# A change to a kernel

A Trainium2 kernel in raw Bass. Each change is traced through the code before it is run; then its result is given, and at the end why.

## The inputs

The reference program's inputs, by name, type and shape:

~~~text
x: float32 [32, 128, 128]
ctx_1024: float32 [32, 128, 128]
mask_BxS2_bf1: bool [32, 128]
mask_BxS_ik0: int32 [32, 128]
L0_xattn_Wq: float32 [128, 128]
L0_xattn_bq: float32 [128]
L0_xattn_Wk: float32 [128, 128]
L0_xattn_bk: float32 [128]
L0_xattn_Wv: float32 [128, 128]
L0_xattn_bv: float32 [128]
L0_xattn_Wo: float32 [128, 128]
L0_xattn_bo: float32 [128]
L0_ffn_w_gate: float32 [128, 8]
L0_ffn_w1: float32 [8, 128, 512]
L0_ffn_w2: float32 [8, 512, 128]
L1_xattn_Wq: float32 [128, 1024]
L1_xattn_Wkv: float32 [128, 2048]
L1_xattn_Wout: float32 [1024, 128]
L1_xattn_bout: float32 [128]
L1_ffn_w1: float32 [128, 512]
L1_ffn_b1: float32 [512]
L1_ffn_w2: float32 [512, 128]
L1_ffn_b2: float32 [128]
~~~

## The kernel

This version passes the check below. Parts that the changes do not touch are left out, as marked.

~~~python
import concourse.bass as bass
from concourse import mybir
from contextlib import ExitStack
FP32 = mybir.dt.float32
FP32R = mybir.dt.float32r
BF16 = mybir.dt.bfloat16
U8 = mybir.dt.uint8
U32 = mybir.dt.uint32
I32 = mybir.dt.int32
ALU = mybir.AluOpType
ACT = mybir.ActivationFunctionType
AXX = mybir.AxisListType.X
NB = 32
P = 128
NH = 16
G = 4
NU = NH // G
DH0 = P // NH
DH1 = 64
INNER = NH * DH1
PAIRS = INNER // P
NE = 8
HC = 4
REPS = 4
TILE = 2 * P
REGION = NB * P + TILE
# ... lines 27 to 29 left out
FILL1 = 1e6
# ... lines 31 to 39 left out
def over_steps(engine, step, first, last, ahead, behind=2):
    loop_start = (behind + 1) // 2
    loop_end = (NB - 1 - ahead) // 2
    for n in range(first, 2 * loop_start):
        step(n, n % 2)
    with engine.Fori(loop_start, loop_end) as i:
        step(i * 2, 0)
        step(i * 2 + 1, 1)
    for n in range(2 * loop_end, last + 1):
        step(n, n % 2)
def exists(m):
    return not isinstance(m, int) or 0 <= m < NB
# ... lines 52 to 59 left out
def build(nc, x, ctx_in, mask_keys, mask_queries, wq0, bq0, wk0, bk0, wv0, bv0, wo0, bo0,
          gate_w, moe_w1, moe_w2, wq1, wkv1, wout1, bout1, ffn_w1, ffn_b1, ffn_w2, ffn_b2, out, c_dram, xs, ys):
    ctx = ExitStack()
    with ctx:
        def sb(name, shape, dt=FP32):
            return ctx.enter_context(nc.sbuf_tensor(name, shape, dt))
        def sem(name):
            return ctx.enter_context(nc.semaphore(name))
        ctx.enter_context(nc.allow_non_contiguous_dma(reason="small bias and weight layouts"))
        bank = [ctx.enter_context(nc.psum_tensor(f"bank{i}", [P, 512], FP32)) for i in range(8)]
        S_BANK, T_BANK = bank[0:2], bank[2:4]
        M_BANK, M2_BANK = bank[7], bank[5]
        ident = sb("ident", [P, P])
        ones3 = sb("ones3", [P, P], BF16)
        one1 = sb("one1", [1, 1])
        ones_row = sb("ones_row", [P, 512], BF16)
        expo = sb("expo", [P, 1])
        iota_e = sb("iota_e", [P, NE])
        iota_t = sb("iota_t", [P, NB - 1])
        region = sb("region", [P, NE])
        upper = sb("upper", [P, P], BF16)
        onesb = sb("onesb", [P, P], BF16)
        zero = sb("zero", [P, P])
        X = sb("X", [P, NB, P])
        nat0 = sb("nat0", [P, 4, P])
        wqkT = sb("wqkT", [P, 2, P])
        wv0T = sb("wv0T", [P, P])
        wo0T = sb("wo0T", [P, P])
        bqk = sb("bqk", [P, 2])
        patt = sb("patt", [1, P])
        pcol = sb("pcol", [P, 1])
        brow_f = sb("brow_f", [1, 5, 3, P])
        brow_b = sb("brow_b", [1, 4, 3, P], BF16)
        brow = sb("brow", [P, 4, P], BF16)
        mk_bc = sb("mk_bc", [P, NB * P], U8)
        mk3 = sb("mk3", [3, NB * P], U8)
        mk_rows = sb("mk_rows", [P, NB * P], BF16)
        mq_i = sb("mq_i", [NB, P], I32)
        mq_f = sb("mq_f", [NB, 3, P])
        mq_b = sb("mq_b", [NB, 3, P], BF16)
# ... lines 100 to 106 stand in the diff
        wout = sb("wout", [P, PAIRS, P])
        gw = sb("gw", [P, NE])
        w1 = sb("w1", [P, NE, HC * P])
        w2 = sb("w2", [P, NE, HC, P])
        f1 = sb("f1", [P, HC * P])
        f2 = sb("f2", [P, HC, P])
        fb1 = sb("fb1", [P, HC])
# ... lines 114 to 117 left out
        XN = sb("XN", [P, 2, P])
        CX = sb("CX", [P, 2, P])
        XCT = sb("XCT", [P, 2, 2, P])
        QF = sb("QF", [P, 2, NU, P])
        HF = sb("HF", [P, 2, NU, P])
        QS = sb("QS", [P, 2, NU, P], FP32R)
        QC, KC, PARTS = QF[:, 0, 0, :], QF[:, 1, 0, :], HF[:, 0, :, :]
# ... lines 125 to 130 stand in the diff
        RB = sb("RB", [P, P])
        nmx = sb("nmx", [P, 2, NH])
        den = sb("den", [P, 2, NH])
        rden = sb("rden", [P, 2, NH])
        PR = sb("PR", [P, NU, G * P])
        PT = sb("PT", [P, 2, G * P])
        XND = sb("XND", [P, P])
        XDT = sb("XDT", [P, P])
        H = sb("H", [P, 2, HC, P])
# ... lines 140 to 144 left out
        next_row = sb("next_row", [P, NE])
# ... lines 146 to 150 left out
        topv = sb("topv", [P, 2, NB])
        tope = sb("tope", [P, 2, NB])
        gap = sb("gap", [P, NB])
        egap = sb("egap", [P, NB])
# ... lines 155 to 161 stand in the diff
        XL, XT, YB = (PR[:, k, 0:TILE].rearrange("p (h s) -> p h s", h=2) for k in range(3))
# ... lines 163 to 169 stand in the diff
        c_ready, c_stored, c_loaded = (sem(s) for s in ("c_ready", "c_stored", "c_loaded"))
        parts_ready, out_stored = sem("parts_ready"), [sem("out_stored0"), sem("out_stored1")]
        def wait_apart(engine, *counts):
            counts = [(s, v if isinstance(v, int) else engine.to_reg(v)) for s, v in counts]
            engine.wait_ge(const_ready, 1)
            for s, v in counts:
                wait(engine, s, v)
        def names(prefix, words):
            return {w: sem(f"{prefix}_{w}") for w in words.split()}
        common = "stat var veps rstd xn ctx0 ctx1 tr xct "
        a = names("a", common + "kq v0 qc qh ql kc kh kl kw qw vc qs bd s mx e rd rb t pt0 pt1 pv oT rt oN o x")
        c = names("c", common + "v vc y yc s mx e rd nm t pt0 pt1 pv oT o x")
        rt = names("rt", "stat var veps rstd xn kept tr xct lg lgc top8 topi tope hot chosen cnt place next picked slots "
                         "placed sc0 sc1 zeroed tiles final gap egap")
# ... lines 184 to 187 left out
        x_v = x.rearrange("b s d -> s b d")
        flat_mask = mask_keys.rearrange("b s -> (b s)")
# ... lines 190 to 222 left out
        def scale_pool(pool, s, m, p, g):
            wait(pool, s["rd"], NU * m + g + 1)
            unit = PR[:, g, :].rearrange("p (j k) -> p j k", j=G)
            nc.gpsimd.tensor_tensor(unit, unit, rden[:, p, G * g:G * g + G].unsqueeze(2).broadcast_to([P, G, P]),
                                    ALU.mult).then_inc(s["nm"], 1)
        def diagonal(p):
            first = VZ[:, p, :, 0:DH0]
            (row, (step, count), inner) = first.ap
            return bass.AP(first.tensor, first.offset, [row, [step + DH0, count], inner])
        def scaled_units(n, p):
            return [(n - 1, 1 - p, NU - 1)] + [(n, p, g) for g in range(NU - 1)]
        def spread(m_parity, operand):
            base = 2 * 4 * P * m_parity + 4 * P * operand
            return ys[base:base + 4 * P, :]
        def slots(n, p):
            q = 1 - p
            return [((n, p, k), (n - 1, q, k + 2) if k < 2 else (n, p, k - 2), (n - 1, q, k + 1) if k < 3 else (n, p, 0))
# ... lines 240 to 263 stand in the diff
                        sp.dma_start(KBD[32 * j:32 * j + 32, 1 - p, :, j, :].bitcast(FP32), rows).then_inc(a["bd"], 16)
                    wait_apart(sp, (a["qw"], 32 * (m + 1)))
                    sp.dma_start(QS[:, 1 - p, :, :].bitcast(FP32),
# ... lines 267 to 272 stand in the diff
                    sp.dma_start(spread(p, 1).rearrange("(c o i) s -> c o i s", o=2, i=2),
                                 PARTS[:, 0:2, :].unsqueeze(1).broadcast_to([P, 2, 2, P])).then_inc(a["kw"], 16)
                    wait_apart(sp, (a["ql"], m + 1), (a["qs"], 16 * (m - 1)))
# ... lines 276 to 299 stand in the diff
                    row = nc.s_assert_within(t * TILE + shift, e * REGION, e * REGION + NB * P)
                    wait_apart(sp, (b["tr"], t))
                    sp.dma_start(XL, xs[bass.ds(row, TILE), :].rearrange("(p h) d -> p h d", h=2)).then_inc(b["xl"], 16)
            total = starts[NE]
            wait_apart(sp, (b["tr"], total))
            sp.dma_start(XL, xs[0:TILE, :].rearrange("(p h) d -> p h d", h=2)).then_inc(b["xl"], 16)
# ... lines 306 to 311 left out
                    sp.dma_start(out[n - 2], acc[:, p, :]).then_inc(out_stored[p], 16)
            over_steps(sp, step1, -2, NB + 1, 3)
            sp.wait_ge(out_stored[0], 8 * NB)
            sp.wait_ge(out_stored[1], 8 * NB)
# ... lines 316 to 347 stand in the diff
                    nc.gpsimd.tensor_copy(RB[:].rearrange("p (h d) -> p h d", h=NH),
                                          rden[:, 1 - p, :].unsqueeze(2).broadcast_to([P, NH, DH0])).then_inc(a["rb"], 1)
                if exists(n - 2):
# ... lines 351 to 359 stand in the diff
                    wait_apart(pool, (rt["xn"], n - 1), *([(rt[f"sc{p}"], 2 * loads(n - 4, p))] if exists(n - 4) else []))
                    nc.gpsimd.tensor_copy(XK[:, p, :], XND[:]).then_inc(rt["kept"], 1)
# ... lines 362 to 368 stand in the diff
            pool.wait_ge(rt["final"], 1)
            wait_apart(pool, (b["st"], total * 16))
            def step1(n, p):
                for k, (m, r, g) in enumerate(scaled_units(n, p)):
# ... lines 373 to 378 left out
                    if k == 2 and exists(n + 3):
                        g = n + 3
                        wait_apart(pool, (mix["done"], g - 1))
                        nc.gpsimd.tensor_copy(gidx[:, 1 - p, :].unsqueeze(2), slot[:, :, bass.ds(g, 1)]).then_inc(mix["idx"], 1)
                        wait_apart(pool, (mix["idx"], g + 1))
                        for i in range(2):
                            nc.gpsimd.indirect_dma_start(GY[:, 1 - p, i, :], None, ys,
                                                         bass.IndirectOffsetOnAxis(gidx[:, 1 - p, i:i + 1], 0)).then_inc(mix[f"g{1 - p}"], 16)
# ... lines 387 to 399 stand in the diff
                wait(act, free_sem, free_count)
                k = 2 if both else 1
                nc.scalar.activation(XCT[:, p, 0:k, :], M_BANK[:, 0:k * P].rearrange("p (k s) -> p k s", k=k),
                                     ACT.Copy).then_inc(s["xct"], 1)
            def exponentials(s, m, p, g):
                wait_apart(act, (s["mx"], NU * m + g + 1), (s["t"], NU * (m - 1) + g + 1))
                for j in range(G):
                    h = G * g + j
                    last = nc.scalar.activation(PR[:, g, j * P:(j + 1) * P], S_BANK[g % 2][:, j * P:(j + 1) * P], ACT.Exp,
                                                bias=nmx[:, p, h:h + 1], accum_out=den[:, p, h:h + 1])
                last.then_inc(s["e"], 1)
            def read_PT(s, m, g):
                act.wait_ge(s["t"], NU * m + g + 1)
                wait(act, s["pv"], NU * m + g - 1)
                nc.scalar.activation(PT[:, g % 2, :], T_BANK[g % 2][:], ACT.Copy).then_inc(s["pt1"], 1)
            def step0(n, p):
# ... lines 416 to 420 left out
                if exists(l):
                    act.wait_ge(a["qc"], l + 1)
                    wait(act, a["qw"], 32 * l)
                    nc.scalar.activation(PARTS[:, 2, :].bitcast(FP32R), QC, ACT.Copy).then_inc(a["qh"], 1)
# ... lines 425 to 428 left out
                if exists(n - 1):
                    act.wait_ge(a["pv"], NU * n)
                    wait(act, a["o"], n - 2)
                    nc.scalar.activation(OT0[:, q, :], bank[6][:, 0:P], ACT.Copy).then_inc(a["oT"], 1)
# ... lines 433 to 437 left out
                if exists(m):
                    act.wait_ge(a["v0"], m + 1)
                    wait(act, a["pv"], NU * (m - 1))
# ... lines 441 to 446 stand in the diff
            total = act.value_load(tile_start[0:1, NE:NE + 1], min_val=NE, max_val=MAX_TILES)
            with act.Fori(0, total) as t:
                for k in range(2):
# ... lines 450 to 452 left out
            def step1(n, p):
                q, m = 1 - p, n + 1
                def read_v(half):
                    act.wait_ge(c["v"], 2 * m + half + 1)
                    wait(act, c["pv"], NU * (m - 1))
                    nc.scalar.activation(V1[:, q, 8 * half:8 * half + 8, :], bank[4][:].rearrange("p (h d) -> p h d", h=8),
                                         ACT.Copy).then_inc(c["vc"], 1)
                def read_heads(half):
                    act.wait_ge(c["pv"], NU * (n - 1) + 2 * half + 2)
                    wait(act, c["o"], n - 2)
                    nc.scalar.activation(OT[:, q, 4 * half:4 * half + 4, :].rearrange("p c s -> p (c s)"), bank[5 + half][:],
                                         ACT.Copy).then_inc(c["oT"], 1)
# ... lines 465 to 486 left out
            over_steps(act, step1, -2, NB + 1, 3)
        @block.vector
        def _(dve):
            chain = [0]
            def link(ins):
# ... lines 492 to 532 stand in the diff
                                        AXX, ALU.max, negate=True).then_inc(s["mx"], 1)
            def sums_reciprocal(s, m, p, g):
                dve.wait_ge(s["e"], NU * m + g + 1)
                nc.vector.reciprocal(rden[:, p, G * g:G * g + G], den[:, p, G * g:G * g + G]).then_inc(s["rd"], 1)
            def read_PT(s, m, g):
                dve.wait_ge(s["t"], NU * m + g + 1)
                wait(dve, s["pv"], NU * m + g - 1)
# ... lines 540 to 545 stand in the diff
                    dve.wait_ge(a["e"], NU * n)
                    nc.vector.reciprocal(rden[:, q, :], den[:, q, :]).then_inc(a["rd"], 1)
                if exists(n - 1):
                    read_PT(a, n - 1, 2)
                if exists(n - 4):
                    dve.wait_ge(rt["cnt"], n - 3)
                    nc.vector.tensor_tensor(place[:], M_BANK[:, 0:NE], next_row[:], ALU.add).then_inc(rt["place"], 1)
                    wait(dve, rt["place"], n - 3)
                    nc.vector.tensor_tensor(next_row[:], M_BANK[:, NE:2 * NE], next_row[:], ALU.add).then_inc(rt["next"], 1)
                    nc.vector.tensor_tensor(picked[:], hot1[:], place[:].unsqueeze(1).broadcast_to([P, 2, NE]),
                                            ALU.mult).then_inc(rt["picked"], 1)
# ... lines 557 to 560 left out
                if exists(l):
                    dve.wait_ge(a["kq"], l + 1)
                    nc.vector.scalar_tensor_tensor(KC, bank[4][:, 0:P], bqk[:, 1:2], mk_bc[:, bass.ds(l * P, P)],
                                                   ALU.add, ALU.mult).then_inc(a["kc"], 1)
# ... lines 565 to 592 left out
                    nc.vector.tensor_copy(scat_idx[:, p, :].unsqueeze(2), slot_f[:, :, bass.ds(n - 4, 1)]).then_inc(rt["placed"], 1)
# ... lines 594 to 608 left out
                if exists(n - 3):
                    wait(dve, rt["hot"], n - 2)
                    wait(dve, rt["cnt"], n - 3)
                    nc.vector.tensor_tensor(chosen[:], hot1[:, 0, :], hot1[:, 1, :], ALU.add).then_inc(rt["chosen"], 1)
# ... lines 613 to 618 left out
                if exists(n - 1):
                    dve.wait_ge(a["oT"], n)
                    wait(dve, a["rt"], n)
                    nc.vector.tensor_tensor(OT0[:, q, :], OT0[:, q, :], M2_BANK[:, 2 * P:3 * P], ALU.mult).then_inc(a["oN"], 1)
                if exists(n + 3):
                    norm_dve_apply(dve, a, n + 3, q)
                if exists(n - 1):
                    dve.wait_ge(a["o"], n)
                    xrow = X[:, bass.ds(n - 1, 1), :].rearrange("p o d -> p (o d)")
                    nc.vector.tensor_tensor(xrow, M2_BANK[:, 0:P], xrow, ALU.add).then_inc(a["x"], 1)
            over_steps(dve, step0, -3, NB + 3, 3, 4)
            dve.wait_ge(rt["slots"], NB)
# ... lines 631 to 637 stand in the diff
            link(nc.vector.tensor_tensor(span, place[:].unsqueeze(2).broadcast_to([P, NE, NB - 1]),
                                         iota_t[:].unsqueeze(1).broadcast_to([P, NE, NB - 1]), ALU.is_gt))
            link(nc.vector.tensor_reduce(tiles[:, 0, 0:NE], span, AXX, ALU.add))
            link(nc.vector.memset(tiles[:, 1:3, :], 0.0))
            link(nc.vector.tensor_scalar(tiles[:, 1, 1:NE + 1], tiles[:, 0, 0:NE], 1.0, None, ALU.add))
            now, other, shift = 1, 2, 1
            while shift < NE + 1:
                nc.vector.tensor_copy(tiles[:, other, 0:shift], tiles[:, now, 0:shift])
                link(nc.vector.tensor_tensor(tiles[:, other, shift:], tiles[:, now, shift:], tiles[:, now, 0:NE + 1 - shift], ALU.add))
                now, other, shift = other, now, 2 * shift
            nc.vector.tensor_copy(tile_start[:], tiles[:, now, :])
            link(nc.vector.tensor_scalar(tiles[:, 3, :], tiles[:, now, :], float(TILE), None, ALU.mult))
            link(nc.vector.tensor_tensor(place[:], region[:], tiles[:, 3, 0:NE], ALU.subtract))
# ... lines 651 to 673 left out
            def step1(n, p):
# ... lines 675 to 720 left out
                if exists(n - 2):
                    dve.wait_ge(d["h"], n - 1)
                    wait(dve, d["y"], n - 2)
                    for k in range(HC):
                        last = nc.vector.tensor_scalar(H[:, 0, k, :], bank[4][:, k * P:(k + 1) * P], fb1[:, k:k + 1], 0.0,
# ... lines 726 to 738 left out
                if exists(n - 2):
                    dve.wait_ge(d["y"], n - 1)
                    wait(dve, out_stored[p], loads(n - 4, p))
                    nc.vector.tensor_tensor(acc[:, p, :], bank[7][:, 0:P],
                                            X[:, bass.ds(n - 2, 1), :].rearrange("p o d -> p (o d)"),
                                            ALU.add).then_inc(d["x"], 1)
                if exists(n - 1):
                    dve.wait_ge(c["o"], n)
                    xrow = X[:, bass.ds(n - 1, 1), :].rearrange("p o d -> p (o d)")
                    nc.vector.tensor_tensor(xrow, bank[7][:, 0:P], xrow, ALU.add).then_inc(c["x"], 1)
            over_steps(dve, step1, -2, NB + 1, 3)
        @block.tensor
# ... lines 751 to 779 stand in the diff
                if both:
                    pe.wait_ge(s[f"ctx{p}"], loads(m, p))
                wait(pe, m_free, m_count)
                last = nc.tensor.transpose(M_BANK[:, 0:P], XN[:, p, :], ident[:])
                if both:
                    last = nc.tensor.transpose(M_BANK[:, P:2 * P], CX[:, p, :], ident[:])
                last.then_inc(s["tr"], 1)
            def transpose_unit(s, m, g):
                wait(pe, s["e"] if s is a else s["nm"], NU * m + g + 1)
                wait(pe, s[f"pt{g % 2}"], 2 * m + g // 2)
                for j in range(G):
                    last = nc.tensor.transpose(T_BANK[g % 2][:, j * P:(j + 1) * P], PR[:, g, j * P:(j + 1) * P], ident[:])
# ... lines 792 to 797 stand in the diff
                        waits += [(a["qs"], 16 * (m + 1)), (a["bd"], 16 * G * (m + 1))]
                    wait_apart(pe, *waits)
                    mm(S_BANK[g % 2][:].rearrange("p (j k) -> p j k", j=G), ones3[:],
                       mk_rows[:, bass.ds(m * P, P)].unsqueeze(1).broadcast_to([P, G, P]), start=True, stop=False,
                       skip_group_check=True)
                    mm(S_BANK[g % 2][:], QS[:, p, g, :], KBD[:, p, g, :, :].rearrange("p j s -> p (j s)"),
                       start=False, stop=True, skip_group_check=True).then_inc(a["s"], 1)
                def values(m, p, g):
# ... lines 806 to 809 left out
                    for j in range(G):
                        h = G * g + j
                        last = mm(bank[6][:, 0:P], VZ[:, p, h, :], PT[:, g % 2, j * P:(j + 1) * P],
                                  start=(h == 0), stop=(h == NH - 1))
                    last.then_inc(a["pv"], 1)
# ... lines 815 to 820 left out
                for k, (scored, turned, used) in enumerate(slots(n, p)):
# ... lines 822 to 841 left out
                    if k == 2 and exists(n - 2):
                        wait(pe, rt["xn"], n - 1)
                        wait(pe, *((rt["lgc"], n - 2) if exists(n - 3) else (a["vc"], m)))
                        nc.tensor.transpose(M_BANK[:, 0:P], XND[:], ident[:]).then_inc(rt["tr"], 1)
                    if k == 2 and exists(n - 1):
                        wait(pe, a["rb"], n)
                        wait(pe, a["oN"], n - 1)
                        nc.tensor.transpose(M2_BANK[:, 2 * P:3 * P], RB[:], ident[:]).then_inc(a["rt"], 1)
                    if k == 3 and exists(m):
                        wait(pe, *((rt["xct"], n - 1) if exists(n - 2) else (a["vc"], m)))
                        mm(M_BANK[:, 0:P], XCT[:, q, 1, :], wv0T[:], start=True, stop=False)
                        mm(M_BANK[:, 0:P], ones3[:], brow[:, 0, :], start=False, stop=True).then_inc(a["v0"], 1)
                    if k == 0 and exists(l):
                        project()
                    if k == 3 and exists(n - 1):
                        wait(pe, a["oN"], n)
                        if exists(l):
                            pe.wait_ge(a["xct"], l + 1)
                        else:
                            wait(pe, a["x"], n - 1)
# ... lines 862 to 867 stand in the diff
                for k in range(2):
                    last = nc.tensor.transpose(bank[2][:, k * P:(k + 1) * P], XL[:, k, :], ident[:])
                last.then_inc(b["tr"], 1)
            pe.wait_ge(rt["tiles"], 1)
            starts = [pe.value_load(tile_start[0:1, e:e + 1], min_val=0, max_val=MAX_TILES) for e in range(NE + 1)]
            transpose_tile(0)
            for e in range(NE):
                with pe.Fori(starts[e], starts[e + 1]) as t:
                    pe.wait_ge(b["xt"], t + 1)
                    for k in range(2):
                        pe.wait_ge(b[f"hr{k}"], t)
                        for i in range(HC):
                            last = mm(bank[k][:, i * P:(i + 1) * P], w1[:, e, i * P:(i + 1) * P], XT[:, k, :], start=True, stop=True)
                        last.then_inc(b[f"h{k}"], 1)
                    transpose_tile(t + 1)
                    for k in range(2):
                        pe.wait_ge(b[f"hr{k}"], t + 1)
                        pe.wait_ge(b[f"yc{k}"], t)
                        for i in range(HC):
                            last = mm(bank[4 + k][:, 0:P], H[:, k, i, :], w2[:, e, i, :], start=(i == 0), stop=(i == HC - 1))
# ... lines 888 to 893 stand in the diff
                    if half:
                        pe.wait_ge(c["vc"], 2 * m + 1)
                    else:
                        pe.wait_ge(c["yc"], NU * (m + 1))
                    mm(bank[4][:], XCT[:, q, 1, :], wv1[:, 512 * half:512 * half + 512], start=True, stop=True).then_inc(c["v"], 1)
                def project_y(g):
# ... lines 900 to 902 left out
                    else:
                        pe.wait_ge(c["yc"], NU * m + g)
                        if g == 3 and exists(n - 2):
                            pe.wait_ge(d["hr"], n - 1)
                    for j in range(G):
                        last = mm(bank[4][:, j * P:(j + 1) * P], A[:, G * g + j, :], XCT[:, q, 0, :], start=True, stop=True)
                    last.then_inc(c["y"], 1)
                def scores(m, p, g):
                    wait(pe, c["yc"], NU * m + g + 1)
# ... lines 912 to 917 left out
                def values(m, p, g):
# ... lines 919 to 923 left out
                    for j in range(G):
                        h = G * g + j
                        rows = slice(DH1 * (j % 2), DH1 * (j % 2 + 1))
                        cols = 2 * P * (g % 2) + P * (j // 2)
                        last = mm(bank[5 + g // 2][rows, cols:cols + P], V1[:, p, h, :], PT[:, g % 2, j * P:(j + 1) * P],
                                  start=True, stop=True)
                    last.then_inc(c["pv"], 1)
                for k, (scored, turned, used) in enumerate(slots(n, p)):
# ... lines 932 to 942 left out
                    if k == 2 and exists(n - 2):
# ... lines 944 to 949 left out
                        for kk in range(HC):
                            last = mm(bank[4][:, kk * P:(kk + 1) * P], f1[:, kk * P:(kk + 1) * P], XDT[:], start=True, stop=True)
# ... lines 952 to 1002 left out
    for name, rows in (("expert_inputs", NE * REGION), ("expert_outputs", MAX_TILES * TILE)):
        args.append(nc.dram_tensor(name, (rows, P), FP32, kind="Internal").ap())
# ... lines 1005 to 1007 left out
~~~

## The check

Each version is built for the chip and then run in the instruction-level simulator with its race detector on. The run must end, and the outputs must be finite and agree with the reference within bounds. A version can fail by a data race, a semaphore race, a deadlock, NaN or inf, wrong values, a read of memory that it has not written, or a refusal by the build. The simulator fills memory that was never written with NaN and refuses most reads of bytes that still belong to an earlier tile. The race detector takes semaphore waits and drains, with what follows from them, as order. Queue order serves between TensorE's matmuls and transposes, except in the row-tile case below; on another engine it does not order a compute instruction's write after an earlier compute instruction's read, whatever the distance. It also counts as data races, when nothing orders them, two engines on one PSUM bank and 32-partition quadrant, reads included; two matmuls from different row tiles of one tiling mode into one bank and quadrant; and two Pool instructions in which different Q7 cores both read or both write the same 16 partitions, the cores being counted from each operand's start partition. A wait on an engine's compute instruction covers its earlier compute instructions. Most reads of SBUF or PSUM bytes last written under another tensor's name are refused, padding included.

## Change 1, to the kernel above

~~~diff
--- before.py
+++ after.py
@@ -100,7 +100,6 @@
         c_rows = sb("c_rows", [P, NB * P], BF16)
         YT = sb("YT", [P, 2, NH, P])
         VZ = YT
-        nat1 = YT[:, 0, :, :].rearrange("p (i k) s -> p i (k s)", i=2)
         qkT = YT[:, 1, :, :].rearrange("p (i k) s -> p i k s", i=2)
         A = sb("A", [P, NH, P])
         wv1 = sb("wv1", [P, INNER])
@@ -125,6 +124,7 @@
         KBD = sb("KBD", [P, 2, NU, G, P], FP32R)
         wide = sb("wide", [P, 2 * 2 * PAIRS, P])
         XK = wide[:, 0:2, :]
+        nat1 = wide[:, 2 * PAIRS:, :].rearrange("p (i k) s -> p i (k s)", i=2)
         V1 = wide[:, 0:2 * PAIRS, :].rearrange("p (a k) s -> p a (k s)", a=2).rearrange("p a (h d) -> p a h d", h=NH)
         OT = wide[:, 2 * PAIRS:, :].rearrange("p (a k) s -> p a k s", a=2)
         OT0 = sb("OT0", [P, 2, P])
@@ -155,7 +155,6 @@
         gate = sb("gate", [P, 2, NB])
         tiles = sb("tiles", [P, 4, NE + 1])
         tile_start = sb("tile_start", [P, NE + 1], I32)
-        fill_row = sb("fill_row", [P, NE], I32)
         row_shift = sb("row_shift", [P, NE], I32)
         slot_f = sb("slot_f", [P, 2, NB])
         slot = sb("slot", [P, 2, NB], U32)
@@ -163,7 +162,11 @@
         gidx = sb("gidx", [P, 2, 2], U32)
         GY = QF[:, 0, :, :].rearrange("p (a i) s -> p a i s", a=2)
         acc = QF[:, 1, 0:2, :]
-        ld_setup, ld_w0, ld_w1, ld_ffn, ld_x = (sem(s) for s in ("ld_setup", "ld_w0", "ld_w1", "ld_ffn", "ld_x"))
+        ld_bias, ld_mask, ld_w0, ld_w1, ld_ffn = (sem(s) for s in ("ld_bias", "ld_mask", "ld_w0", "ld_w1", "ld_ffn"))
+        ld_bqk, ld_gate, ld_nat1, ld_x0, ld_x, ld_w2, ld_mq = (
+            sem(s) for s in ("ld_bqk", "ld_gate", "ld_nat1", "ld_x0", "ld_x", "ld_w2", "ld_mq"))
+        vz_zeroed, l1_tr, l1_copy, l1_a, l1_done, rows_clear = (
+            sem(s) for s in ("vz_zeroed", "l1_tr", "l1_copy", "l1_a", "l1_done", "rows_clear"))
         const_ready, pool_self, dve_self = (sem(s) for s in ("const_ready", "pool_self", "dve_self"))
         set_pe, set_copy, rows_moved, bd_zeroed = (sem(s) for s in ("set_pe", "set_copy", "rows_moved", "bd_zeroed"))
         rows_zeroed = sem("rows_zeroed")
@@ -240,24 +243,49 @@
                     for k in range(NU)]
         @block.sync
         def _(sp):
-            for src, i in ((wq0, 0), (wk0, 1), (wv0, 2), (wo0, 3)):
+            for src, i in ((wq0, 0), (wk0, 1)):
                 sp.dma_start(nat0[:, i, :], src).then_inc(ld_w0, 16)
-            sp.dma_start(mq_i[:], mask_queries).then_inc(ld_setup, 16)
-            sp.dma_start(mk_bc[:], flat_mask.partition_broadcast(P)).then_inc(ld_setup, 16)
-            sp.dma_start(mk3[:], flat_mask.partition_broadcast(3)).then_inc(ld_setup, 16)
-            for i, src in enumerate((bv0, bo0, bout1, ffn_b2)):
-                sp.dma_start(brow_f[0:1, i, 0, :], src.unsqueeze(0)).then_inc(ld_setup, 16)
-            for i, src in enumerate((bq0, bk0)):
-                sp.dma_start(bqk[:, i:i + 1], src.unsqueeze(1)).then_inc(ld_setup, 16)
-            for k in range(4):
-                sp.dma_start(X[:, 8 * k:8 * k + 8, :], x_v[:, 8 * k:8 * k + 8, :]).then_inc(ld_x, 16)
-            sp.wait_ge(const_ready, 1)
-            sp.wait_ge(parts_ready, 1)
-            for r in range(3):
-                sp.dma_start(brow[r:r + 1, :, :], brow_b[0:1, :, r, :]).then_inc(rows_moved, 16)
+            sp.dma_start(X[:, 0:2, :], x_v[:, 0:2, :]).then_inc(ld_x0, 16)
+            def early_loads(n):
+                if n == -3:
+                    for i, src in enumerate((bq0, bk0)):
+                        sp.dma_start(bqk[:, i:i + 1], src.unsqueeze(1)).then_inc(ld_bqk, 16)
+                    sp.dma_start(mk_bc[:, 0:4 * P], flat_mask[0:4 * P].partition_broadcast(P)).then_inc(ld_mask, 16)
+                    sp.dma_start(mk3[:], flat_mask.partition_broadcast(3)).then_inc(ld_mask, 16)
+                    for src, i in ((wv0, 2), (wo0, 3)):
+                        sp.dma_start(nat0[:, i, :], src).then_inc(ld_w2, 16)
+                    for i, src in enumerate((bv0, bo0, bout1, ffn_b2)):
+                        sp.dma_start(brow_f[0:1, i, 0, :], src.unsqueeze(0)).then_inc(ld_bias, 16)
+                    sp.dma_start(gw[:], gate_w).then_inc(ld_gate, 16)
+                if n == -1:
+                    sp.wait_ge(const_ready, 1)
+                    sp.wait_ge(parts_ready, 1)
+                    for r in range(3):
+                        sp.dma_start(brow[r:r + 1, :, :], brow_b[0:1, :, r, :]).then_inc(rows_moved, 16)
+                    sp.dma_start(ys[2 * NB * P:, :].rearrange("(k p) d -> p k d", p=P),
+                                 zero[:].unsqueeze(1).broadcast_to([P, 2 * NE, P])).then_inc(rt["zeroed"], 16)
+                if n == 0:
+                    sp.dma_start(w1[:], moe_w1.rearrange("e d h -> d e h")).then_inc(ld_ffn, 16)
+                    sp.dma_start(mq_i[:], mask_queries).then_inc(ld_mq, 16)
+                if n == 1:
+                    sp.dma_start(w2[:], moe_w2.rearrange("e (c p) d -> p e c d", p=P)).then_inc(ld_ffn, 16)
+                if n == 2:
+                    sp.dma_start(nat1[:, 0, :], wq1).then_inc(ld_nat1, 16)
+                    sp.dma_start(nat1[:, 1, :], wkv1[:, 0:INNER]).then_inc(ld_nat1, 16)
+                    sp.dma_start(wv1[:], wkv1[:, INNER:]).then_inc(ld_w1, 16)
+                if n == 3:
+                    sp.dma_start(wout[:], wout1.rearrange("(c p) d -> p c d", p=P)).then_inc(ld_w1, 16)
+                    sp.dma_start(f1[:], ffn_w1).then_inc(ld_ffn, 16)
+                    sp.dma_start(f2[:], ffn_w2.rearrange("(c p) d -> p c d", p=P)).then_inc(ld_ffn, 16)
+                    sp.dma_start(fb1[:], ffn_b1.rearrange("(c p) -> p c", p=P)).then_inc(ld_ffn, 16)
+            def zero_rows(k):
+                rows = xs.rearrange("(e r) d -> r e d", e=NE)[bass.ds(k * P, P)]
+                sp.dma_start(rows, zero[:].unsqueeze(1).broadcast_to([P, NE, P])).then_inc(rows_clear, 16)
             def step0(n, p):
                 if exists(n + 1):
                     m = n + 1
+                    if isinstance(n, int) and m < 2:
+                        sp.wait_ge(bd_zeroed, m + 1)
                     wait_apart(sp, (a["kw"], 16 * (m + 1)), (a["s"], NU * (m - 1)))
                     for j in range(G):
                         rows = spread(1 - p, 1).rearrange("(g j x) s -> j x g s", g=NU, j=G)[j]
@@ -267,6 +295,10 @@
                                  spread(1 - p, 0).rearrange("(g x) s -> x g s", g=NU)).then_inc(a["qs"], 16)
                 if exists(n + 3):
                     load_ctx(sp, a, n + 3, 1 - p)
+                if isinstance(n, int):
+                    early_loads(n)
+                if exists(n):
+                    zero_rows(n)
                 if exists(n + 2):
                     m = n + 2
                     wait_apart(sp, (a["kl"], m + 1), (a["bd"], 16 * G * (m - 1)))
@@ -276,24 +308,17 @@
                     for o in range(2):
                         sp.dma_start(spread(p, 0).rearrange("(c o i) s -> o c i s", o=2, i=2)[o],
                                      PARTS[:, 2 + o, :].unsqueeze(1).broadcast_to([P, 2, P])).then_inc(a["qw"], 16)
-            sp.wait_ge(bd_zeroed, 1)
-            sp.dma_start(ys[2 * NB * P:, :].rearrange("(k p) d -> p k d", p=P),
-                         zero[:].unsqueeze(1).broadcast_to([P, 2 * NE, P])).then_inc(rt["zeroed"], 16)
             over_steps(sp, step0, -3, NB, 3)
             sp.wait_ge(c_ready, 1)
             sp.dma_start(c_dram, mq_b[:]).then_inc(c_stored, 16)
             sp.wait_ge(c_stored, 16)
-            sp.wait_ge(rows_zeroed, 2)
+            sp.wait_ge(rows_zeroed, 5)
             sp.dma_start(c_rows[0:3, :].rearrange("r (b s) -> r b s", b=NB), c_dram.rearrange("b r s -> r b s")).then_inc(c_loaded, 16)
             sp.wait_ge(rt["tiles"], 1)
             starts = [sp.value_load(tile_start[0:1, e:e + 1], min_val=0, max_val=MAX_TILES) for e in range(NE + 1)]
-            for e in range(NE):
-                fill = sp.value_load(fill_row[0:1, e:e + 1], min_val=e * REGION, max_val=e * REGION + NB * P)
-                sp.dma_start(xs[bass.ds(fill, TILE), :].rearrange("(k p) d -> p k d", p=P),
-                             zero[:].unsqueeze(1).broadcast_to([P, 2, P])).then_inc(rt["zeroed"], 16)
             sp.wait_ge(rt["sc0"], NB * 16)
             sp.wait_ge(rt["sc1"], NB * 16)
-            sp.wait_ge(rt["zeroed"], (NE + 1) * 16)
+            sp.wait_ge(rt["zeroed"], 16)
             for e in range(NE):
                 shift = sp.value_load(row_shift[0:1, e:e + 1], min_val=0, max_val=e * REGION)
                 with sp.Fori(starts[e], starts[e + 1]) as t:
@@ -316,32 +341,39 @@
         @block.gpsimd
         def _(pool):
             nc.gpsimd.memset(ident[:], 0.0).then_inc(pool_self, 1)
-            nc.gpsimd.memset(ones_row[:], 0.0)
-            nc.gpsimd.memset(ones3[:], 0.0)
-            nc.gpsimd.memset(brow[:], 0.0).then_inc(pool_self, 1)
-            nc.gpsimd.memset(expo[:], -0.5)
-            nc.gpsimd.iota(iota_e[:], [[1, NE]], base=0, channel_multiplier=0, allow_small_or_imprecise_dtypes=True)
-            nc.gpsimd.iota(iota_t[:], [[TILE, NB - 1]], base=TILE, channel_multiplier=0, allow_small_or_imprecise_dtypes=True)
-            nc.gpsimd.memset(onesb[:], 1.0)
-            nc.gpsimd.memset(upper[:], 1.0).then_inc(pool_self, 1)
-            nc.gpsimd.memset(zero[:], 0.0)
-            nc.gpsimd.iota(next_row[:], [[REGION, NE]], base=0, channel_multiplier=0, allow_small_or_imprecise_dtypes=True)
-            nc.gpsimd.iota(region[:], [[REGION, NE]], base=0, channel_multiplier=0, allow_small_or_imprecise_dtypes=True)
+            nc.gpsimd.memset(patt[0:1, 3:], 0.0)
             for k in range(3):
                 nc.gpsimd.memset(patt[0:1, k:k + 1], bf16_parts(FILL0)[k])
-            nc.gpsimd.memset(patt[0:1, 3:], 0.0)
-            pool.wait_ge(pool_self, 3)
-            nc.gpsimd.memset(ones_row[0:3, :], 1.0)
-            nc.gpsimd.memset(ones3[0:3, :], 1.0).then_inc(pool_self, 1)
-            nc.gpsimd.affine_select(out=upper[:], in_=upper[:], compare_op=ALU.is_gt, fill=0.0, base=0,
-                                    pattern=[[1, P]], channel_multiplier=-1).then_inc(pool_self, 1)
+            nc.gpsimd.memset(one1[:], 1.0)
+            nc.gpsimd.memset(expo[:], -0.5)
+            pool.wait_ge(pool_self, 1)
             nc.gpsimd.affine_select(out=ident[:], in_=ident[:], compare_op=ALU.not_equal, fill=1.0, base=0,
-                                    pattern=[[-1, P]], channel_multiplier=1).then_inc(pool_self, 1)
-            pool.wait_ge(pool_self, 6)
-            nc.gpsimd.memset(one1[:], 1.0).then_inc(const_ready, 1)
-            nc.gpsimd.memset(KBD[:].rearrange("p a g j s -> p (a g j s)").bitcast(FP32), 0.0).then_inc(bd_zeroed, 1)
-            nc.gpsimd.memset(mk_rows[:], 0.0).then_inc(rows_zeroed, 1)
-            nc.gpsimd.memset(c_rows[:], 0.0).then_inc(rows_zeroed, 1)
+                                    pattern=[[-1, P]], channel_multiplier=1).then_inc(const_ready, 1)
+            flat_kbd = KBD[:].rearrange("p a g j s -> p a (g j s)").bitcast(FP32)
+            nc.gpsimd.memset(flat_kbd[:, 0, :], 0.0).then_inc(bd_zeroed, 1)
+            nc.gpsimd.memset(ones3[:], 0.0).then_inc(pool_self, 1)
+            nc.gpsimd.memset(brow[:], 0.0).then_inc(pool_self, 1)
+            def late_constants(n):
+                if n == -2:
+                    pool.wait_ge(pool_self, 3)
+                    nc.gpsimd.memset(ones3[0:3, :], 1.0).then_inc(rows_zeroed, 1)
+                    nc.gpsimd.memset(mk_rows[:].bitcast(FP32), 0.0).then_inc(rows_zeroed, 1)
+                    nc.gpsimd.memset(flat_kbd[:, 1, :], 0.0).then_inc(bd_zeroed, 1)
+                    nc.gpsimd.memset(zero[:], 0.0).then_inc(rows_zeroed, 1)
+                    nc.gpsimd.iota(iota_e[:], [[1, NE]], base=0, channel_multiplier=0, allow_small_or_imprecise_dtypes=True)
+                    nc.gpsimd.iota(iota_t[:], [[TILE, NB - 1]], base=TILE, channel_multiplier=0, allow_small_or_imprecise_dtypes=True)
+                    nc.gpsimd.memset(onesb[:], 1.0)
+                    nc.gpsimd.memset(upper[:], 1.0).then_inc(pool_self, 1)
+                    nc.gpsimd.iota(next_row[:], [[REGION, NE]], base=0, channel_multiplier=0, allow_small_or_imprecise_dtypes=True)
+                    nc.gpsimd.iota(region[:], [[REGION, NE]], base=0, channel_multiplier=0, allow_small_or_imprecise_dtypes=True)
+                    pool.wait_ge(pool_self, 4)
+                    nc.gpsimd.affine_select(out=upper[:], in_=upper[:], compare_op=ALU.is_gt, fill=0.0, base=0,
+                                            pattern=[[1, P]], channel_multiplier=-1).then_inc(rows_zeroed, 1)
+                if n == 0:
+                    nc.gpsimd.memset(ones_row[:].bitcast(FP32), 0.0).then_inc(pool_self, 1)
+                    pool.wait_ge(pool_self, 5)
+                    nc.gpsimd.memset(ones_row[0:3, :], 1.0)
+                    nc.gpsimd.memset(c_rows[:].bitcast(FP32), 0.0).then_inc(rows_zeroed, 1)
             def step0(n, p):
                 if exists(n - 1):
                     wait_apart(pool, (a["rd"], n), (a["rt"], n - 1))
@@ -351,9 +383,11 @@
                     norm_pool(pool, rt, n - 2, p)
                 if exists(n + 3):
                     norm_pool(pool, a, n + 3, 1 - p)
+                if isinstance(n, int):
+                    late_constants(n)
                 for k in (1, 2):
                     if exists(n - 4):
-                        wait_apart(pool, (rt["placed"], n - 3), (rt["kept"], n - 3))
+                        wait_apart(pool, (rt["placed"], n - 3), (rt["kept"], n - 3), (rows_clear, 16 * (n - 3)))
                         nc.gpsimd.indirect_dma_start(xs, bass.IndirectOffsetOnAxis(scat_idx[:, p, k - 1:k], 0), XK[:, p, :],
                                                      None).then_inc(rt[f"sc{p}"], 16)
                 if exists(n - 2):
@@ -362,7 +396,7 @@
             over_steps(pool, step0, -3, NB + 3, 3, 4)
             pool.wait_ge(rt["tiles"], 1)
             total = pool.value_load(tile_start[0:1, NE:NE + 1], min_val=NE, max_val=MAX_TILES)
-            pool.wait_ge(rt["zeroed"], (NE + 1) * 16)
+            pool.wait_ge(rt["zeroed"], 16)
             with pool.Fori(0, total) as t:
                 wait_apart(pool, (b["yc0"], t + 1), (b["yc1"], t + 1))
                 pool.dma_start(ys[bass.ds(t * TILE, TILE), :].rearrange("(p h) d -> p h d", h=2), YB).then_inc(b["st"], 16)
@@ -387,13 +421,10 @@
             over_steps(pool, step1, -3, NB + 1, 3)
         @block.scalar
         def _(act):
-            for t, src in ((nat1[:, 0, :], wq1), (nat1[:, 1, :], wkv1[:, 0:INNER]), (wv1[:], wkv1[:, INNER:]),
-                           (gw[:], gate_w), (wout[:], wout1.rearrange("(c p) d -> p c d", p=P))):
-                act.dma_start(t, src).then_inc(ld_w1, 16)
-            for t, src in ((w1[:], moe_w1.rearrange("e d h -> d e h")),
-                           (w2[:], moe_w2.rearrange("e (c p) d -> p e c d", p=P)), (f1[:], ffn_w1),
-                           (f2[:], ffn_w2.rearrange("(c p) d -> p c d", p=P)), (fb1[:], ffn_b1.rearrange("(c p) -> p c", p=P))):
-                act.dma_start(t, src).then_inc(ld_ffn, 16)
+            for k in range(5):
+                lo, hi = (2, 8) if k == 0 else (6 * k + 2, 6 * k + 8)
+                act.dma_start(X[:, lo:hi, :], x_v[:, lo:hi, :]).then_inc(ld_x, 16)
+            act.dma_start(mk_bc[:, 4 * P:], flat_mask[4 * P:].partition_broadcast(P)).then_inc(ld_x, 16)
             def read_xct(s, m, p, both, free_sem, free_count):
                 M_BANK = M2_BANK if s is a else bank[7]
                 act.wait_ge(s["tr"], m + 1)
@@ -441,6 +472,15 @@
                     nc.scalar.activation(diagonal(q), M_BANK[:, 0:P].rearrange("p (h d) -> p h d", h=NH),
                                          ACT.Copy).then_inc(a["vc"], 1)
             over_steps(act, step0, -3, NB, 3)
+            for t in range(4):
+                act.wait_ge(l1_tr, t + 1)
+                i, k = t // 2, 4 * (t % 2)
+                nc.scalar.activation(qkT[:, i, k:k + 4, :].rearrange("p c s -> p (c s)"), bank[t][:], ACT.Copy).then_inc(l1_copy, 1)
+            for g in range(NU):
+                act.wait_ge(l1_a, g + 1)
+                even_odd = A[:, 8 * (g // 2):8 * (g // 2) + 8, :].rearrange("p (j o) s -> p o j s", o=2)
+                nc.scalar.activation(even_odd[:, g % 2], bank[g][:].rearrange("p (j s) -> p j s", j=G), ACT.Copy,
+                                     scale=float(DH1) ** -0.5).then_inc(l1_done, 1)
             act.wait_ge(rt["gap"], 1)
             nc.scalar.activation(egap[:], gap[:], ACT.Exp).then_inc(rt["egap"], 1)
             act.wait_ge(rt["tiles"], 1)
@@ -492,41 +532,38 @@
                 chain[0] += 1
                 ins.then_inc(dve_self, 1)
                 dve.wait_ge(dve_self, chain[0])
-            dve.wait_ge(set_pe, 2)
-            nc.vector.tensor_copy(wqkT[:].rearrange("p i c -> p (i c)"), bank[1][:, 0:2 * P])
-            nc.vector.tensor_copy(wv0T[:], bank[1][:, 2 * P:3 * P])
-            nc.vector.tensor_copy(wo0T[:], bank[1][:, 3 * P:4 * P])
-            nc.vector.memset(den[:, 0, :], 0.0).then_inc(set_copy, 1)
-            for t in range(2 * PAIRS // 4):
-                dve.wait_ge(set_pe, 3 + t)
-                i, k = t // 2, 4 * (t % 2)
-                nc.vector.tensor_copy(qkT[:, i, k:k + 4, :].rearrange("p c s -> p (c s)"), bank[2 + t % 2][:]).then_inc(set_copy, 1)
-            for g in range(NU):
-                dve.wait_ge(set_pe, 7 + g)
-                even_odd = A[:, 8 * (g // 2):8 * (g // 2) + 8, :].rearrange("p (j o) s -> p o j s", o=2)
-                nc.vector.tensor_scalar(even_odd[:, g % 2], bank[2 + g % 2][:].rearrange("p (j s) -> p j s", j=G),
-                                        float(DH1) ** -0.5, None, ALU.mult).then_inc(set_copy, 1)
-            SETUP_COPIES = 1 + 4 + NU
-            dve.wait_ge(set_copy, SETUP_COPIES)
             link(nc.vector.memset(VZ[:], 0.0))
-            dve.wait_ge(ld_setup, 16 * (5 + 2 + 2))
-            link(nc.vector.tensor_copy(brow_b[:, :, 0, :], brow_f[:, 0:4, 0, :]))
-            link(nc.vector.tensor_tensor(brow_f[:, 0:4, 1, :], brow_f[:, 0:4, 0, :], brow_b[:, :, 0, :], ALU.subtract))
-            link(nc.vector.tensor_copy(brow_b[:, :, 1, :], brow_f[:, 0:4, 1, :]))
-            nc.vector.tensor_tensor(brow_b[:, :, 2, :], brow_f[:, 0:4, 1, :], brow_b[:, :, 1, :],
-                                    ALU.subtract).then_inc(parts_ready, 1)
-            link(nc.vector.tensor_scalar(mq_f[:, 0, :], mq_i[:], -1.0, 1.0, ALU.mult, ALU.add))
-            link(nc.vector.tensor_scalar(mq_f[:, 1, :], mq_f[:, 0, :], -FILL1, None, ALU.mult))
-            link(nc.vector.tensor_copy(mq_b[:, 0, :], mq_f[:, 1, :]))
-            link(nc.vector.tensor_tensor(mq_f[:, 2, :], mq_f[:, 1, :], mq_b[:, 0, :], ALU.subtract))
-            link(nc.vector.tensor_copy(mq_b[:, 1, :], mq_f[:, 2, :]))
-            nc.vector.tensor_tensor(mq_b[:, 2, :], mq_f[:, 2, :], mq_b[:, 1, :], ALU.subtract).then_inc(c_ready, 1)
-            dve.wait_ge(set_pe, 1)
-            link(nc.vector.tensor_copy(pcol[:], bank[0][:, 0:1]))
-            dve.wait_ge(rows_zeroed, 1)
-            nc.vector.tensor_scalar(mk_rows[0:3, :], mk3[:], -1.0, pcol[0:3, 0:1], ALU.add, ALU.mult)
-            link(nc.vector.tensor_scalar(bqk[:, 0:1], bqk[:, 0:1], float(DH0) ** -0.5, None, ALU.mult))
-            dve.wait_ge(ld_x, 64)
+            def weights_and_masks(n):
+                if n == -3:
+                    dve.wait_ge(ld_x0, 16)
+                if n == -2:
+                    dve.wait_ge(set_pe, 1)
+                    nc.vector.tensor_copy(wqkT[:].rearrange("p i c -> p (i c)"), bank[1][:, 0:2 * P]).then_inc(set_copy, 1)
+                    dve.wait_ge(ld_bqk, 32)
+                    dve.wait_ge(ld_mask, 32)
+                    link(nc.vector.tensor_scalar(bqk[:, 0:1], bqk[:, 0:1], float(DH0) ** -0.5, None, ALU.mult))
+                if n == -1:
+                    dve.wait_ge(set_pe, 2)
+                    nc.vector.tensor_copy(wv0T[:], bank[2][:, 0:P])
+                    nc.vector.tensor_copy(wo0T[:], bank[2][:, P:2 * P])
+                    link(nc.vector.tensor_copy(pcol[:], bank[2][:, 2 * P:2 * P + 1]))
+                    dve.wait_ge(ld_bias, 64)
+                    link(nc.vector.tensor_copy(brow_b[:, :, 0, :], brow_f[:, 0:4, 0, :]))
+                    link(nc.vector.tensor_tensor(brow_f[:, 0:4, 1, :], brow_f[:, 0:4, 0, :], brow_b[:, :, 0, :], ALU.subtract))
+                    link(nc.vector.tensor_copy(brow_b[:, :, 1, :], brow_f[:, 0:4, 1, :]))
+                    nc.vector.tensor_tensor(brow_b[:, :, 2, :], brow_f[:, 0:4, 1, :], brow_b[:, :, 1, :],
+                                            ALU.subtract).then_inc(parts_ready, 1)
+                    dve.wait_ge(rows_zeroed, 4)
+                    nc.vector.tensor_scalar(mk_rows[0:3, :], mk3[:], -1.0, pcol[0:3, 0:1], ALU.add, ALU.mult).then_inc(set_copy, 1)
+                    dve.wait_ge(ld_x, 96)
+                if n == 0:
+                    dve.wait_ge(ld_mq, 16)
+                    link(nc.vector.tensor_scalar(mq_f[:, 0, :], mq_i[:], -1.0, 1.0, ALU.mult, ALU.add))
+                    link(nc.vector.tensor_scalar(mq_f[:, 1, :], mq_f[:, 0, :], -FILL1, None, ALU.mult))
+                    link(nc.vector.tensor_copy(mq_b[:, 0, :], mq_f[:, 1, :]))
+                    link(nc.vector.tensor_tensor(mq_f[:, 2, :], mq_f[:, 1, :], mq_b[:, 0, :], ALU.subtract))
+                    link(nc.vector.tensor_copy(mq_b[:, 1, :], mq_f[:, 2, :]))
+                    nc.vector.tensor_tensor(mq_b[:, 2, :], mq_f[:, 2, :], mq_b[:, 1, :], ALU.subtract).then_inc(c_ready, 1)
             def row_max(s, m, p, g):
                 dve.wait_ge(s["s"], NU * m + g + 1)
                 nc.vector.tensor_reduce(nmx[:, p, G * g:G * g + G], S_BANK[g % 2][:].rearrange("p (j k) -> p j k", j=G),
@@ -540,6 +577,8 @@
                 nc.vector.tensor_copy(PT[:, g % 2, :], T_BANK[g % 2][:]).then_inc(s["pt0"], 1)
             def step0(n, p):
                 q, l = 1 - p, n + 2
+                if isinstance(n, int):
+                    weights_and_masks(n)
                 if exists(n):
                     row_max(a, n, p, 0)
                 if exists(n - 1):
@@ -631,7 +670,6 @@
             dve.wait_ge(rt["next"], NB)
             dve.wait_ge(a["x"], NB)
             e_axis = iota_e[:].unsqueeze(1).broadcast_to([P, NB, NE])
-            nc.vector.tensor_copy(fill_row[:], next_row[:])
             nc.vector.tensor_tensor(gap[:], topv[:, 1, :], topv[:, 0, :], ALU.subtract).then_inc(rt["gap"], 1)
             link(nc.vector.tensor_tensor(place[:], next_row[:], region[:], ALU.subtract))
             span = route[3].rearrange("p n e -> p e n")[:, :, 0:NB - 1]
@@ -751,29 +789,41 @@
         def _(pe):
             mm = nc.tensor.matmul
             pe.wait_ge(const_ready, 1)
-            mm(bank[0][:, 0:1], patt[:], one1[:], start=True, stop=True).then_inc(set_pe, 1)
-            pe.wait_ge(ld_w0, 64)
-            for i in range(4):
+            pe.wait_ge(ld_w0, 32)
+            for i in range(2):
                 last = nc.tensor.transpose(bank[1][:, i * P:(i + 1) * P], nat0[:, i, :], ident[:])
             last.then_inc(set_pe, 1)
-            pe.wait_ge(ld_w1, 80)
-            for t in range(2 * PAIRS // 4):
-                i, k = t // 2, 4 * (t % 2)
-                if t >= 2:
-                    pe.wait_ge(set_copy, 1 + t - 1)
-                for j in range(4):
-                    last = nc.tensor.transpose(bank[2 + t % 2][:, j * P:(j + 1) * P], nat1[:, i, (k + j) * P:(k + j + 1) * P], ident[:])
-                last.then_inc(set_pe, 1)
-            for g in range(NU):
-                pe.wait_ge(set_copy, 1 + 4 + max(0, g - 1))
-                for j in range(G):
-                    h = 8 * (g // 2) + 2 * j + g % 2
-                    rows = slice(DH1 * (h % 2), DH1 * (h % 2 + 1))
-                    last = mm(bank[2 + g % 2][:, j * P:(j + 1) * P], qkT[rows, 0, h // 2, :], qkT[rows, 1, h // 2, :],
-                              start=True, stop=True)
-                last.then_inc(set_pe, 1)
-            pe.wait_ge(set_copy, 1 + 4 + NU)
-            pe.wait_ge(rows_moved, 48)
+            def late_weights(n):
+                if n == -2:
+                    pe.wait_ge(set_copy, 1)
+                if n == -1:
+                    pe.wait_ge(ld_w2, 32)
+                    for i in range(2):
+                        nc.tensor.transpose(bank[2][:, i * P:(i + 1) * P], nat0[:, 2 + i, :], ident[:])
+                    mm(bank[2][:, 2 * P:2 * P + 1], patt[:], one1[:], start=True, stop=True).then_inc(set_pe, 1)
+                    pe.wait_ge(rows_moved, 48)
+                    pe.wait_ge(rows_zeroed, 1)
+                    pe.wait_ge(set_copy, 2)
+            def second_layer(n):
+                if n == NB + 1:
+                    pe.wait_ge(ld_nat1, 32)
+                    pe.wait_ge(a["e"], NU * NB)
+                    pe.wait_ge(a["pt0"], 2 * NB)
+                    pe.wait_ge(a["pt1"], 2 * NB)
+                    for t in range(4):
+                        i, k = t // 2, 4 * (t % 2)
+                        for j in range(4):
+                            last = nc.tensor.transpose(bank[t][:, j * P:(j + 1) * P], nat1[:, i, (k + j) * P:(k + j + 1) * P], ident[:])
+                        last.then_inc(l1_tr, 1)
+                if n == NB + 2:
+                    pe.wait_ge(l1_copy, 4)
+                    for g in range(NU):
+                        for j in range(G):
+                            h = 8 * (g // 2) + 2 * j + g % 2
+                            rows = slice(DH1 * (h % 2), DH1 * (h % 2 + 1))
+                            last = mm(bank[g][:, j * P:(j + 1) * P], qkT[rows, 0, h // 2, :], qkT[rows, 1, h // 2, :],
+                                      start=True, stop=True)
+                        last.then_inc(l1_a, 1)
             def transpose_in(s, m, p, both, m_free, m_count):
                 M_BANK = M2_BANK if s is a else bank[7]
                 pe.wait_ge(s["xn"], m + 1)
@@ -792,6 +842,9 @@
                 last.then_inc(s["t"], 1)
             def step0(n, p):
                 q, m, l = 1 - p, n + 1, n + 2
+                if isinstance(n, int):
+                    late_weights(n)
+                    second_layer(n)
                 def scores(m, p, g):
                     waits = [(a["e"], NU * m + g - 1)]
                     if g == 0:
@@ -862,6 +915,7 @@
                         mm(M2_BANK[:, 0:P], OT0[:, q, :], wo0T[:], start=True, stop=False)
                         mm(M2_BANK[:, 0:P], ones3[:], brow[:, 1, :], start=False, stop=True).then_inc(a["o"], 1)
             over_steps(pe, step0, -3, NB + 3, 3, 4)
+            pe.wait_ge(l1_done, NU)
             pe.wait_ge(ld_ffn, 80)
             def transpose_tile(t):
                 pe.wait_ge(b["xl"], t * 16 + 16)
@@ -888,6 +942,7 @@
                         last.then_inc(b[f"y{k}"], 1)
             total = starts[NE]
             pe.wait_ge(c_loaded, 16)
+            pe.wait_ge(ld_w1, 32)
             def step1(n, p):
                 q, m = 1 - p, n + 1
                 def project_v(half):
~~~

### Trace

1. Hunks in order.
- `nat1` moves from `YT[:, 0]` to `wide[:, 2 * PAIRS:]`, which is also `OT`.
- `fill_row` goes.
- The load semaphores are split; `l1_tr`, `l1_copy`, `l1_a`, `rows_clear` and others are new.
- SP: the loads move into `early_loads(n)`; `zero_rows(k)` clears `xs` block by block; the `fill_row` DMAs and the wait before the `ys` zeroing are removed.
- Pool: constants are reordered into `late_constants(n)`; scatters also wait on `rows_clear`; the `zeroed` count becomes 16.
- ACT: weight loads are replaced by loads of X and `mk_bc`; second-layer copies through banks 0-3 follow step0.
- DVE: setup moves into `weights_and_masks(n)`.
- PE: setup moves into `late_weights` and `second_layer`; waits on `l1_done` and `ld_w1` are added.

2. The moved `nat1`. `XK` is `wide[:, 0:2, :]` and `nat1` starts at row 16, so they are disjoint. `OT` is written only in the step1 phase, after `pe.wait_ge(l1_done, NU)`, which follows the transposes that read `nat1`. All are views of the one tensor `wide`, so no name is crossed. The placement closes.

3. `qkT` is `YT[:, 1]`, half of `VZ`. Could ACT overwrite `VZ` while values are still being read? ACT's last step is n=32, where `act.wait_ge(a["pv"], NU * n)` asks for 128, all 32 items by 4 units. The `qkT` copies come after that, so this closes. `vz_zeroed` is never used, but the VZ memset is linked before `set_copy` is incremented, and PE waits for `set_copy` 1 at n=-2, upstream of ACT's diagonal writes.

4. Banks 0-3 in `second_layer`. At n=33 PE waits for `e` 128, `pt0` 64 and `pt1` 64; `e` also covers the `row_max` reads through `mx`. At n=34 it waits for `l1_copy` 4. For one g, the rows depend only on g % 2, so each bank gets a single row tile: heads 0,2,4,6 use rows 0-63 in bank 0, heads 1,3,5,7 use rows 64-127 in bank 1. No two row tiles meet in one bank. ACT reads bank g after `l1_a` g+1. That part closes, provided `ld_nat1` arrives.

5. Does `ld_nat1` arrive? The call is `over_steps(sp, step0, -3, NB, 3)`, so `behind` stays 2. `loop_start = (behind + 1) // 2` gives 1 and `loop_end = (32 - 1 - 3) // 2` gives 14. Python steps are `range(-3, 2)`: -3, -2, -1, 0, 1. The `Fori` covers n=2..27 with `i * 2` expressions, and integers resume at 28..32. `if isinstance(n, int): early_loads(n)` therefore never calls with n=2 or n=3.

6. Consequence. `nat1`, `wv1`, `wout`, `f1`, `f2` and `fb1` are never loaded. `ld_nat1` stays at 0, and PE at n=33 stops at `pe.wait_ge(ld_nat1, 32)`. `ld_ffn` would stay at 32 of 80 and `ld_w1` at 0 of 32. ACT then waits for `l1_tr` 1 for ever. This hang is certain if the run gets as far as step 33. PE, DVE and Pool pass `behind=4`, giving Python steps -3..3, so their own special steps do run.

7. Who orders `zero` for its first reader? SP at n=-1 issues the `ys[2 * NB * P:, :]` DMA with `zero[:]` as source. Pool writes it in `late_constants(-2)`: `nc.gpsimd.memset(zero[:], 0.0).then_inc(rows_zeroed, 1)`, the third `rows_zeroed` increment. The old text waited for `bd_zeroed`, which followed the memset in Pool's order; that wait is gone.

8. SP's waits before that DMA at n=-1. `bd_zeroed` m+1 = 1 is the first KBD half, issued before step0. `a["kw"]` 16 and `a["qw"]` 32 are SP's own DMAs for item 0. `const_ready` is the ident select, earlier again. `parts_ready` comes from DVE at n=-1; before it DVE waits for `set_pe` 2 and `ld_bias` 64, while `dve.wait_ge(rows_zeroed, 4)` stands after the `parts_ready` increment. `set_pe` 2 comes from PE before its own `rows_zeroed` wait, which asks only for 1.

9. Could a Pool increment later than the memset be reached indirectly? In Pool's step -2, `norm_pool(pool, a, 1, ...)` precedes `late_constants`; the next is `norm_pool` for item 2 in step -1. DVE's printed use for item 2, `norm_dve_apply(dve, a, n + 3, q)` at n=-1, stands after `weights_and_masks`. PE at n=-2 handles item 0. `load_ctx` and `norm_pool` are left out, but printed lines give no path. The read of `zero` by SP's DMA and Pool's write stay unordered: a data race, or a read of unwritten bytes if the DMA wins in time. SP needs the spread DMA round trips of item 0 first, so the memset probably lands earlier, leaving the missing order as the report.

10. `zero_rows(0)` at SP n=0 reads the same tensor. SP's end of step -1 waits for `a["kl"]` 2; DVE's part of item 1 follows `rows_zeroed` 4. That later read is ordered.

11. `brow`: Pool's memset precedes Pool's norm for item 0, and item 0's chain reaches SP through `kl` 1. This closes as far as printed. `ones3[0:3]` has PE's `rows_zeroed` 1.

12. `rows_clear`: SP issues `zero_rows(n)` each step without a wait on `rows_clear` for the previous one, all on one semaphore. Pool at n=4 waits for 16 while later clears may be in flight. The Trainium skill's DMA page says such a wait can be filled by a later DMA's early engine increments, and that completion is not FIFO per issuing engine. The printed `a["kw"]` waits, for later DMAs of the same queue on the same 16 engines, separate clears 0 to 30; nothing separates 30 and 31, and the count is not kept per parity like `sc0`/`sc1`. For clears 30 and 31 this is a semaphore race candidate, first met at Pool step 34.

13. Operands: `mk_rows[:].bitcast(FP32)` and its like are whole-word zero memsets in SBUF, which is legal. The PSUM sources go to DVE and ACT only.

14. Weighing. Three faults stand: the unordered `zero` read at SP step -1, the shared `rows_clear` count of clears 30 and 31, and the never-issued loads that stop PE at step 33. The hang is the most certain; the `zero` race is met far earlier and exists on every schedule unless a left-out line orders it. The forecast is that the version fails, with the data race on `zero` reported first and the hang as the main alternative.

Verdict before the run: it fails with a data race (chance of passing: 2 in 100).

### Result

The version failed with a data race.

~~~text
RaceCondition: Single-core race (core 0)
READ(zero) without proper synchronization with prior op WRITE(zero) which is Pool instruction #24, but this READ is only synchronized with Pool instructions through #20. The current op is SDMA packets on HWDGE queue of SP (qSPDynamicHW) engines 0,1,2,3,4,5,6,7,8,9,10,11,12,13,14,15 (#28 on engine 0).
Prior Instruction I-762 :  PL Memset out=[dt.float32@zero_set:[[128, 128], [1, 128]]] mode=Const constant=0  update:S[rows_zeroed]++1
Current Instruction I-92 :  SP DMACopy out=[dt.float32@expert_outputs_set+1048576:[[128, 128], [16384, 16], [1, 128]]] in=[dt.float32@zero_set:[[128, 128], [0, 16], [1, 128]]] queue=qSPDynamicHW mode=Copy oob_is_err=True cce_op=AluOpType.bypass single_packet=False ant_dge_precooked=True  update:S[rt_zeroed]+=16
Prior Instruction Traceback:
  File 
~~~

## Trying a fix

Steps 7 to 9 found it: the `zero` memset is Pool instruction #24, while SP's `expert_outputs` DMA is covered only through #20. `rows_zeroed` 3 supplies the order. Steps 5 and 12 also need mending; `ld_gate`, which has no wait of its own before PE uses `gw`, gets one too.

~~~diff
--- before.py
+++ after.py
@@ -263,4 +263,5 @@
                     for r in range(3):
                         sp.dma_start(brow[r:r + 1, :, :], brow_b[0:1, :, r, :]).then_inc(rows_moved, 16)
+                    sp.wait_ge(rows_zeroed, 3)
                     sp.dma_start(ys[2 * NB * P:, :].rearrange("(k p) d -> p k d", p=P),
                                  zero[:].unsqueeze(1).broadcast_to([P, 2 * NE, P])).then_inc(rt["zeroed"], 16)
@@ -281,4 +282,5 @@
             def zero_rows(k):
                 rows = xs.rearrange("(e r) d -> r e d", e=NE)[bass.ds(k * P, P)]
+                wait_apart(sp, (rows_clear, 16 * k))
                 sp.dma_start(rows, zero[:].unsqueeze(1).broadcast_to([P, NE, P])).then_inc(rows_clear, 16)
             def step0(n, p):
@@ -309,5 +311,5 @@
                         sp.dma_start(spread(p, 0).rearrange("(c o i) s -> o c i s", o=2, i=2)[o],
                                      PARTS[:, 2 + o, :].unsqueeze(1).broadcast_to([P, 2, P])).then_inc(a["qw"], 16)
-            over_steps(sp, step0, -3, NB, 3)
+            over_steps(sp, step0, -3, NB, 3, 4)
             sp.wait_ge(c_ready, 1)
             sp.dma_start(c_dram, mq_b[:]).then_inc(c_stored, 16)
@@ -799,4 +801,5 @@
                 if n == -1:
                     pe.wait_ge(ld_w2, 32)
+                    pe.wait_ge(ld_gate, 16)
                     for i in range(2):
                         nc.tensor.transpose(bank[2][:, i * P:(i + 1) * P], nat0[:, 2 + i, :], ident[:])
~~~

Pool's third `rows_zeroed` increment belongs to the `zero` memset, in a step that does not depend on SP step -1, so the wait cannot close a cycle. `behind=4` makes steps 2 and 3 Python integers, so `ld_nat1` reaches 32, `ld_w1` 32 and `ld_ffn` 80. Each clear now follows the previous clear's increments. The main risk is another lost order around left-out lines, since the first run stopped early; a pass is moderately likely. Chance of passing: 70 in 100.

The patched version passed the check.

The run confirms the four hunks together: the race on `zero` is gone and the run ends. It was not run on a chip. No run tested the `rows_clear`, `ld_gate` or `behind=4` hunk alone, so none is proven by itself. The patch cures the fault. It gives up only the overlap of the last two clears: SP waits for one before issuing the next. That Pool's step -2 does not depend on SP step -1 rests partly on the left-out `norm_pool`.

## Why change 1 failed

The rule comes from the check: only semaphore waits and drains, with what follows from them, order a DMA's read after another engine's write.

In the passing kernel, SP waited for `const_ready` and `bd_zeroed` before this DMA, and both increments stood after the `zero` memset in Pool's order. The change puts the `const_ready` increment and the first `bd_zeroed` increment ahead of that memset.

On a chip this order is missing too. The Trainium skill's page Trainium Architecture — The Big Picture says engines synchronize only through semaphores, so an early DMA could copy unwritten bytes into `expert_outputs`. How often that happens was not measured.

The trace in hindsight. The forecast of the trace was right. Steps 7 to 9 decided it. Steps 9 to 11 rest partly on left-out lines; the message bears out step 9 for this read.

Steps 5 and 6 recount correctly, but the first run stopped before the hang could show. Neither that hang nor step 12's shared `rows_clear` count was seen in a run. In the patched version the loads are issued, and `rows_clear` is still one semaphore, but each clear is ordered after the increments of the clears before it.

The trace missed that nothing waits on the new `ld_gate` for `gw`, though the lines that read `gw` are left out; the patched version adds `pe.wait_ge(ld_gate, 16)`.

To carry over. When a change reorders setup instructions on one engine, recheck for every consumer whether an increment that it waits on, directly or through other engines, still stands on or after the write it needs. Give each newly split load semaphore a waiter before its data is first read.
